# A change to a kernel

A Trainium2 kernel in Tile for eight cores. Each change is traced through the code before it is run; then its result is given, and at the end why.

## The inputs

From the reference program:

~~~python
kernel_name = 'mk_adaln_d1_jaxref_r8_7c14a1'
~~~

The reference program's inputs, by name, type and shape, before any split over the cores:

~~~text
L0_attn_x: bfloat16 [8, 512, 128]
L0_attn_A: bfloat16 [64, 64]
L0_attn_Bw: bfloat16 [64, 128]
L0_attn_Bb: bfloat16 [64]
L0_attn_Cw: bfloat16 [128, 64]
L0_attn_Cb: bfloat16 [128]
L0_attn_Dw: bfloat16 [128, 128]
L0_attn_Db: bfloat16 [128]
L0_attn_W_ih: bfloat16 [384, 128]
L0_attn_b_ih: bfloat16 [384]
L0_attn_W_hh: bfloat16 [384, 128]
L0_attn_b_hh: bfloat16 [384]
L0_attn_proj_w: bfloat16 [128, 128]
L0_attn_proj_b: bfloat16 [128]
L0_attn_gate_w: bfloat16 [2, 128]
L0_attn_gate_b: bfloat16 [2]
L0_ffn_gate_w: bfloat16 [8, 128]
L0_ffn_w1: bfloat16 [8, 128, 512]
L0_ffn_b1: bfloat16 [8, 512]
L0_ffn_w2: bfloat16 [8, 512, 128]
L0_ffn_b2: bfloat16 [8, 128]
L0_c: bfloat16 [8, 128]
L0_wmod: bfloat16 [128, 768]
~~~

## The kernel

This version passes the check below.

~~~python
from contextlib import ExitStack
from concourse import mybir
import concourse.bass as bass
from concourse.masks import make_identity
F32 = mybir.dt.float32
BF = mybir.dt.bfloat16
F16 = mybir.dt.float16
I32 = mybir.dt.int32
AF = mybir.ActivationFunctionType
ALU = mybir.AluOpType
AX = mybir.AxisListType
ET = mybir.EngineType
CORES = ("core_a", "core_b", "hbm")
T = 512
D = 128
NG = 13
WU = 64
C = 8
NJ = 32
TOL_G = 2.0 ** -5
TOL_S = 2.0 ** -4
def input_shard_spec():
    return {"L0_attn_x": (CORES, None, None), "L0_c": (CORES, None)}
def kernel(tc, ins, outs):
    nc = tc.nc
    out = outs[0]
    g = lambda n: ins["L0_attn_" + n]
    te, ve, se, gp, sy = nc.tensor, nc.vector, nc.scalar, nc.gpsimd, nc.sync
    with ExitStack() as ctx:
        cp = ctx.enter_context(tc.tile_pool(name="const", bufs=1))
        wk = ctx.enter_context(tc.tile_pool(name="work", bufs=2))
        pp = ctx.enter_context(tc.tile_pool(name="psum", bufs=1, space=bass.MemoryType.PSUM))
        def bank(tag, shape, dt=F32):
            return pp.tile(shape, dt, name=tag, tag=tag)
        def toks(i, off=0):
            lo = off + 256 * (i // 2) + i % 2
            return slice(lo, lo + 255, 2)
        def load(eng, name, shape, src):
            t = cp.tile(shape, BF, name=name)
            dst = t[:].rearrange("p (a b) d -> p a (b d)", b=2) if name == "x" else t[:]
            eng.dma_start(out=dst, in_=src)
            return t
        eps = cp.tile([128, 1], F32, name="eps")
        ve.memset(eps[:], 1e-5)
        tiny = cp.tile([128, 1], F32, name="tiny")
        se.activation(tiny[:], eps[:], AF.Ln)
        x = load(sy, "x", [128, 4, D], ins["L0_attn_x"][0].rearrange("(a p b) d -> p a b d", p=128, b=2).rearrange("p a b d -> p a (b d)"))
        wmod = load(gp, "wmod", [128, 768], ins["L0_wmod"][:, :])
        wih = load(se, "wih", [128, 3, D], g("W_ih")[:, :].rearrange("(c p) d -> p c d", p=128))
        ccol = load(sy, "ccol", [128, 1], ins["L0_c"][0].unsqueeze(1))
        whh = load(se, "whh", [128, 3, D], g("W_hh")[:, :].rearrange("(c p) d -> p c d", p=128))
        bih = load(sy, "bih", [1, 384], g("b_ih")[:].unsqueeze(0))
        bhh = load(sy, "bhh", [1, 384], g("b_hh")[:].unsqueeze(0))
        sBw = load(sy, "sBw", [64, D], g("Bw")[:, :])
        sA = load(sy, "sA", [64, 2, 64], g("A")[:, :].unsqueeze(1).to_broadcast([64, 2, 64]))
        bbr = load(sy, "bbr", [1, 2, 64], g("Bb")[:].unsqueeze(0).unsqueeze(0).to_broadcast([1, 2, 64]))
        idb = cp.tile([128, 128], BF, name="idb")
        make_identity(nc, idb[:])
        sDw = load(sy, "sDw", [128, D], g("Dw")[:, :])
        sPw = load(sy, "sPw", [128, D], g("proj_w")[:, :])
        sCw = load(sy, "sCw", [128, 2, 64], g("Cw")[:, :].unsqueeze(1).to_broadcast([128, 2, 64]))
        sgw = load(sy, "sgw", [2, D], g("gate_w")[:, :])
        cbr = load(sy, "cbr", [1, D], g("Cb")[:].unsqueeze(0))
        dbr = load(sy, "dbr", [1, D], g("Db")[:].unsqueeze(0))
        pbr = load(sy, "pbr", [1, D], g("proj_b")[:].unsqueeze(0))
        gbr = load(sy, "gbr", [1, 2], g("gate_b")[:].unsqueeze(0))
        fgw = load(sy, "fgw", [8, D], ins["L0_ffn_gate_w"][:, :])
        b1r = load(sy, "b1r", [32, D], ins["L0_ffn_b1"][:, :].rearrange("e (c p) -> (e c) p", p=128))
        b2r = load(sy, "b2r", [8, D], ins["L0_ffn_b2"][:, :])
        w2 = load(sy, "w2", [128, 32, D], ins["L0_ffn_w2"][:, :, :].rearrange("e (c p) h -> p (e c) h", p=128))
        w1 = load(sy, "w1", [128, 8, 512], ins["L0_ffn_w1"][:, :, :].rearrange("e h f -> h e f"))
        order = tc.manual_schedule(engines={ET.PE, ET.Activation, ET.DVE, ET.Pool})
        order.__enter__()
        ones = cp.tile([1, D], BF, name="ones")
        gp.memset(ones[:], 1.0)
        idh = cp.tile([128, 128], F16, name="idh")
        gp.tensor_copy(idh[:], idb[:])
        atb = cp.tile([128, 128], BF, name="atb")
        gp.memset(atb[:], 0.0)
        bxp = cp.tile([128, WU + 256], F16, name="bxp")
        gp.memset(bxp[0:64, 0:WU], 0.0)
        G = [cp.tile([128, T + 1], F16, name=f"G{i}") for i in range(2)]
        for t_ in G:
            gp.memset(t_[:, 0:1], 0.0)
        GL = G[(NG - 1) % 2]
        INJ = cp.tile([128, 4, 4, 128], F16, name="INJ")
        zer = cp.tile([128, 4, 128], F16, name="zer")
        gp.memset(zer[:], 0.0)
        hT = cp.tile([128, T], F16, name="hT")
        wihT = cp.tile([128, 3, D], BF, name="wihT")
        whhT = cp.tile([128, 3, D], BF, name="whhT")
        bwT = cp.tile([128, 64], BF, name="bwT")
        cwT = cp.tile([128, D], F16, name="cwT")
        dwT = cp.tile([128, D], F16, name="dwT")
        pwT = cp.tile([128, D], F16, name="pwT")
        gwT = cp.tile([128, 2], BF, name="gwT")
        fgT = cp.tile([128, 8], F32, name="fgT")
        b1T = cp.tile([128, 32], F32, name="b1T")
        modc = cp.tile([128, 4], F32, name="modc")
        bcol = cp.tile([128, 5], F32, name="bcol")
        gab = cp.tile([128, 2, D], F32, name="gab")
        gaB, gbB = gab[:, 0, :], gab[:, 1, :]
        gx = cp.tile([128, 4, 2], F32, name="gx")
        ybr = cp.tile([1, 2, D], F16, name="ybr")
        w2g = cp.tile([128, 32, D], BF, name="w2g")
        b2g = cp.tile([8, D], F16, name="b2g")
        S = cp.tile([128, 256], F16, name="S")
        Sw = cp.tile([128, NJ], F16, name="Sw")
        Shi = cp.tile([128, 256], BF, name="Shi")
        Slo = cp.tile([128, 256], BF, name="Slo")
        st = cp.tile([128, 4, 6], F32, name="st")
        mv = cp.tile([128, 4, 2], F32, name="mv")
        sd = cp.tile([128, 4], F32, name="sd")
        rs = cp.tile([128, 4], F32, name="rs")
        xn = cp.tile([128, 4, D], F16, name="xn")
        csb = cp.tile([128, 128], F16, name="csb")
        cc_ = cp.tile([128, 3], F32, name="cc_")
        for i in range(4):
            ve.bn_stats(st[:, i, :], x[:, i, :])
        ve.tensor_scalar(cc_[:, 0:1], ccol[:], -80.0, None, ALU.max)
        for i in range(4):
            ve.bn_aggr(mv[:, i, :], st[:, i, :])
        se.activation(cc_[:, 1:2], cc_[:, 0:1], AF.Exp, scale=-1.0)
        se.activation(sd[:], mv[:, :, 1], AF.Ln, bias=eps[:])
        se.activation(rs[:], sd[:], AF.Exp, scale=-0.5)
        ve.tensor_scalar(cc_[:, 1:2], cc_[:, 1:2], 1.0, None, ALU.add)
        ve.reciprocal(cc_[:, 2:3], cc_[:, 1:2])
        ve.tensor_scalar(csb[:], ccol[:].to_broadcast([128, 128]), cc_[:, 2:3], None, ALU.mult)
        se.activation(tiny[:], eps[:], AF.Silu)
        mcp = bank("X0", [128, 16])
        wtp = bank("ZA", [128, 3, D], BF)
        xtp = bank("ZB", [128, T], F16)
        for k in range(3):
            te.matmul(mcp[:, 4 + k:5 + k], bih[:, k * D:(k + 1) * D], ones[:, 0:1], start=True, stop=k == 2)
            if k < 2:
                te.matmul(mcp[:, 4 + k:5 + k], bhh[:, k * D:(k + 1) * D], ones[:, 0:1], start=False, stop=True)
        te.matmul(mcp[:, 7:8], bhh[:, 256:384], ones[:, 0:1], start=True, stop=True)
        for k in range(3):
            te.transpose(wtp[:, k, :], wih[:, k, :], idb[:])
        for k, j in enumerate((1, 0, 4, 3)):
            te.matmul(mcp[:, k:k + 1], wmod[:, j * D:(j + 1) * D], csb[:, 0:1], start=True, stop=True)
        te.matmul(mcp[:, 8:9], bbr[:].rearrange("o a b -> o (a b)"), ones[:, 0:1], start=True, stop=True)
        for i in range(4):
            ve.tensor_scalar(xn[:, i, :], x[:, i, :], mv[:, i, 0:1], rs[:, i:i + 1], ALU.subtract, ALU.mult)
            te.transpose(xtp[:, i * D:(i + 1) * D], xn[:, i, :], idh[:])
        se.copy(wihT[:], wtp[:])
        ve.tensor_copy(modc[:], mcp[:, 0:4])
        ve.tensor_copy(bcol[:], mcp[:, 4:9])
        ve.tensor_scalar(modc[:, 0:4:2], modc[:, 0:4:2], 1.0, None, ALU.add)
        ve.tensor_scalar(bcol[:, 3:4], bcol[:, 3:4], 0.5, None, ALU.mult)
        ile = lambda ap: ap.rearrange("d (q p) -> d p q", q=2)
        two = lambda ap: ap.rearrange("d (p q) -> d p q", q=2)
        ve.tensor_scalar(two(hT[:, 0:256]), ile(xtp[:, 0:256]), modc[:, 0:1], modc[:, 1:2], ALU.mult, ALU.add)
        se.activation(two(hT[:, 256:512]), ile(xtp[:, 256:512]), AF.Identity, bias=modc[:, 1:2], scale=modc[:, 0:1])
        ve.tensor_scalar(INJ[:, :, 0, :], zer[:], bcol[:, 3:4], None, ALU.add)
        stp = bank("s1", [128, 128], BF)
        te.transpose(stp[:, 0:64], sA[:].rearrange("m a k -> m (a k)"), idb[0:64, 0:64])
        te.transpose(stp[:, 64:128], sBw[:], idb[0:64, 0:64])
        for h in range(2):
            hs_ = slice(256 * h, 256 * h + 256)
            for k, tag in ((0, "X1"), (1, "X2"), (2, "X3")):
                ip = bank(tag, [128, 256])
                te.matmul(ip[:], wihT[:, k, :], hT[:, hs_], start=True, stop=True)
                dst = INJ[:, 2 * h:2 * h + 2, k + 1, :]
                src = ip[:].rearrange("p (s t) -> p s t", s=2)
                if k == 1:
                    ve.tensor_scalar(dst, src, bcol[:, k:k + 1], None, ALU.add)
                else:
                    se.activation(dst, src, AF.Identity, bias=bcol[:, k:k + 1])
            if h == 0:
                ve.tensor_copy(bwT[:], stp[:, 64:128])
                bp = bank("s0", [128, WU + 256])
                te.matmul(bp[0:64, 0:256], bwT[:], hT[:, 0:256], start=True, stop=True)
            else:
                te.matmul(bp[64:128, :], bwT[:], hT[:, 256 - WU:512], start=True, stop=True)
        ve.tensor_copy(atb[0:64, 0:64], stp[0:64, 0:64])
        ve.tensor_copy(atb[64:128, 64:128], stp[64:128, 0:64])
        se.activation(bxp[0:64, WU:], bp[0:64, 0:256], AF.Identity, bias=bcol[0:64, 4:5])
        ve.tensor_scalar(bxp[64:128, :], bp[64:128, :], bcol[64:128, 4:5], None, ALU.add)
        wtq = bank("ZA", [128, 3, D], BF)
        for k in range(3):
            te.transpose(wtq[:, k, :], whh[:, k, :], idb[:])
        se.copy(whhT[:, 0:2, :], wtq[:, 0:2, :])
        se.mul(whhT[:, 2, :], wtq[:, 2, :], 0.5)
        state = [None]
        step_no = [-WU]
        live = {}
        def ssm_pe():
            s = step_no[0]
            if s >= C:
                return
            p = bank(f"s{s % 2}", [128, NJ])
            i0 = WU + s
            te.matmul(p[:], idh[:], bxp[:, i0:i0 + 8 * (NJ - 1) + 1:8], start=True, stop=state[0] is None)
            if state[0] is not None:
                te.matmul(p[:], atb[:], state[0], start=False, stop=True)
            live["p"] = p
        def ssm_act():
            s = step_no[0]
            if s >= C:
                return
            step_no[0] += 1
            if s >= 0:
                o = S[:, s:s + 8 * (NJ - 1) + 1:8]
            elif s == -1:
                o = Sw[:]
            else:
                o = wk.tile([128, NJ], F16, name="ss")[:]
            se.activation(o, live["p"][:], AF.Silu)
            state[0] = o
        X = [bank(f"X{j}", [128, 2, 128]) for j in range(4)]
        Z = [bank(z_, [128, 4, 128]) for z_ in ("ZA", "ZB")]
        U = {}
        NU = 4 * NG
        def unit(u):
            if u not in U:
                k, j = u // 4, u % 4
                U[u] = {q: wk.tile([128, 128], F16, name=f"{q}{j}")[:] for q in ("tr", "tz", "z", "zc", "pm", "nn", "b")}
            return U[u]
        def zr(u, q):
            return Z[u % 2][:, 2 * ((u % 4) // 2) + q, :]
        def pe_inj(u):
            if 4 <= u < NU:
                te.matmul(X[u % 4][:], idh[:], INJ[:, u % 4, 0:2, :], start=True, stop=False, skip_group_check=True)
        def pe_w(u):
            if 4 <= u < NU:
                k, j = u // 4, u % 4
                hp = G[(k - 1) % 2][:, 128 * j:128 * j + 128]
                te.matmul(X[j][:, 1, :], whhT[:, 0, :], hp, start=False, stop=False, skip_group_check=True)
                te.matmul(X[j][:, 0, :], whhT[:, 2, :], hp, start=False, stop=True, skip_group_check=True)
                te.matmul(zr(u, 0), idh[:], INJ[:, j, 2, :], start=True, stop=False, skip_group_check=True)
                te.matmul(zr(u, 0), whhT[:, 1, :], hp, start=False, stop=True, skip_group_check=True)
        def act_rz(u):
            if u < NU:
                j, t_ = u % 4, unit(u)
                se.activation(t_["tr"], X[j][:, 1, :] if u >= 4 else INJ[:, j, 1, :], AF.Tanh, scale=0.5)
                se.activation(t_["tz"], zr(u, 0) if u >= 4 else INJ[:, j, 2, :], AF.Tanh, scale=0.5)
        def pool_z(u):
            if u < NU:
                t_ = unit(u)
                gp.tensor_scalar(t_["zc"], t_["tz"], -0.5, 0.5, ALU.mult, ALU.add)
                gp.tensor_scalar(t_["z"], t_["tz"], 0.5, 0.5, ALU.mult, ALU.add)
        def dve_pm(u):
            if u < NU:
                j, t_ = u % 4, unit(u)
                ve.scalar_tensor_tensor(t_["pm"], t_["tr"], 1.0, X[j][:, 0, :] if u >= 4 else INJ[:, j, 0, :], ALU.add, ALU.mult)
        def pe_pm(u):
            if u < NU:
                te.matmul(zr(u, 1), idh[:], INJ[:, u % 4, 3, :], start=True, stop=False, skip_group_check=True)
                te.matmul(zr(u, 1), idh[:], unit(u)["pm"], start=False, stop=True, skip_group_check=True)
        def act_n(u):
            if u < NU:
                se.activation(unit(u)["nn"], zr(u, 1), AF.Tanh)
        def dve_b(u):
            if 0 <= u:
                t_ = unit(u)
                ve.tensor_tensor(t_["b"], t_["zc"], t_["nn"], ALU.mult)
        def dve_scan(u):
            if 0 <= u:
                k, j = u // 4, u % 4
                dst, t_, lo = G[k % 2], unit(u), 128 * j
                ve.tensor_tensor_scan(dst[:, lo + 1:lo + 129], t_["z"], t_["b"], 0.0 if j == 0 else dst[:, lo:lo + 1], ALU.mult, ALU.add)
        extra = {}
        def later(n, f):
            extra.setdefault(n, []).append(f)
        mb = cp.tile([128, 256], F32, name="mb")
        ab = cp.tile([128, 256], F32, name="ab")
        tw = cp.tile([128, 426], BF, name="tw")
        nw = cp.tile([128, 192], F16, name="nw")
        idf = cp.tile([128, 128], F32, name="idf")
        w8 = cp.tile([128, 8], F32, name="w8")
        oneb = cp.tile([128, 1], BF, name="oneb")
        nid = nw[:, 64:192]
        def prep_a():
            p = bank("s0", [128, 256])
            te.matmul(p[:, 0:128], csb[:], wmod[:, 256:384], start=True, stop=True)
            te.matmul(p[:, 128:256], csb[:], wmod[:, 640:768], start=True, stop=True)
            se.copy(mb[:], p[:])
        def prep_b():
            p = bank("s1", [128, 512], BF)
            te.transpose(p[:, 0:128], sCw[:].rearrange("f a s -> f (a s)"), idb[:])
            te.transpose(p[:, 128:256], sDw[:], idb[:])
            te.transpose(p[:, 256:384], sPw[:], idb[:])
            te.transpose(p[:, 384:386], sgw[:], idb[0:2, 0:2])
            te.transpose(p[:, 386:394], fgw[:], idb[0:8, 0:8])
            te.transpose(p[:, 394:426], b1r[:], idb[0:32, 0:32])
            se.copy(tw[:], p[:, 0:426])
        def prep_c():
            p = bank("s0", [128, 4, 2])
            for i in range(4):
                te.matmul(p[:, i, :], hT[:, toks(i)], gwT[:], start=True, stop=False)
                te.matmul(p[:, i, :], ones[:], gbr[:], start=False, stop=True)
            live["gt"] = wk.tile([128, 4, 2], F32, name="gt")
            se.activation(live["gt"][:], p[:], AF.Tanh, scale=0.5)
        pool_jobs = [
            lambda: gp.tensor_scalar(ab[:], mb[:], -1.0, 0.25, ALU.mult, ALU.max),
            lambda: ve.tensor_tensor(ab[:], mb[:], ab[:], ALU.max),
            lambda: gp.tensor_scalar(mb[:], mb[:], 0.0, 2.0, ALU.is_ge, ALU.mult),
            lambda: gp.tensor_scalar(mb[:], mb[:], -1.0, None, ALU.add),
            lambda: gp.tensor_tensor(gab[:].rearrange("p a d -> p (a d)"), mb[:], ab[:], ALU.mult),
            lambda: gp.tensor_copy(gwT[:], tw[:, 384:386]),
            lambda: gp.tensor_tensor(cwT[:], tw[:, 0:128], gaB, ALU.mult),
            lambda: gp.tensor_tensor(dwT[:], tw[:, 128:256], gaB, ALU.mult),
            lambda: gp.tensor_tensor(pwT[:], tw[:, 256:384], gaB, ALU.mult),
            lambda: gp.tensor_copy(fgT[:], tw[:, 386:394]),
            lambda: gp.tensor_copy(b1T[:], tw[:, 394:426]),
            lambda: gp.tensor_tensor(cd[:], cbr[:], dbr[:], ALU.add),
            lambda: gp.tensor_tensor(ybr[:, 0, :], cd[:], gab[0:1, 0, :], ALU.mult),
            lambda: gp.tensor_tensor(ybr[:, 1, :], pbr[:], gab[0:1, 0, :], ALU.mult),
            lambda: gp.tensor_tensor(b2g[:], b2r[:], gab[0:8, 1, :], ALU.mult),
            lambda: gp.memset(nw[:], 0.0),
            lambda: gp.tensor_scalar(nid, idh[:], -1.0, None, ALU.mult),
            lambda: gp.tensor_copy(idf[:], idb[:]),
            lambda: [gp.memset(w8[:, e:e + 1], float(8 - e)) for e in range(8)],
            lambda: gp.memset(oneb[:], 1.0),
            lambda: gp.tensor_scalar(gx[:], live["gt"][:], 0.5, 0.5, ALU.mult, ALU.add),
        ]
        cd = cp.tile([1, D], F32, name="cd")
        later(5, prep_a)
        later(9, prep_b)
        for q, f in enumerate(pool_jobs):
            later(12 + q + (q > 0) + (q > 1), f)
        later(24, prep_c)
        def split_s():
            gp.tensor_copy(Shi[:], S[:])
            gp.tensor_tensor(Slo[:], S[:], Shi[:], ALU.subtract)
        okt = cp.tile([128, 3], F32, name="okt")
        okb = cp.tile([128, 3], BF, name="okb")
        junk = cp.tile([128, 256], F16, name="junk")
        def seams():
            dsp = bank("s1", [128, NJ])
            te.matmul(dsp[:], idh[:], Sw[:], start=True, stop=False, skip_group_check=True)
            te.matmul(dsp[:, 1:NJ], nid, S[:, 7:8 * (NJ - 1):8], start=False, stop=False, skip_group_check=True)
            te.matmul(dsp[:, 0:1], nw[:, 0:128], S[:, 255:256], start=False, stop=True, skip_group_check=True)
            se.activation(junk[:, 0:NJ], dsp[:], AF.Square, scale=1.0 / TOL_S, accum_out=okt[:, 2:3])
        def change(h):
            a_, b_ = G[(NG - 2) % 2], G[(NG - 1) % 2]
            p = live.setdefault("chg", None) or bank("s0", [128, T])
            live["chg"] = p
            sl = slice(1 + 256 * h, 257 + 256 * h)
            te.matmul(p[:, 256 * h:256 * h + 256], idh[:], a_[:, sl], start=True, stop=False, skip_group_check=True)
            te.matmul(p[:, 256 * h:256 * h + 256], nid, b_[:, sl], start=False, stop=True, skip_group_check=True)
        def measure():
            for h in range(2):
                se.activation(junk[:], live["chg"][:, 256 * h:256 * h + 256], AF.Square, scale=1.0 / TOL_G, accum_out=okt[:, h:h + 1])
            gp.tensor_scalar(okb[:], okt[:], 1.0, None, ALU.is_le)
        act_rz(0)
        pool_z(0)
        act_rz(1)
        pool_z(1)
        act_rz(2)
        pool_z(2)
        for n in range(-2, NU):
            dve_b(n)
            dve_pm(n + 2)
            pe_pm(n + 2)
            ssm_pe()
            if n + 3 >= 3:
                act_rz(n + 3)
                pool_z(n + 3)
            act_n(n + 2)
            ssm_act()
            dve_scan(n)
            pe_w(n + 4)
            pe_inj(n + 6)
            for f in extra.get(n, []):
                f()
            if n % 2 == 1:
                ssm_pe()
                ssm_act()
            if n == 4 * (NG - 2) + 1:
                pass
            if step_no[0] == C:
                step_no[0] += 1
                split_s()
                seams()
            if n == 4 * (NG - 1) - 1:
                change(0)
                change(1)
                measure()
        assert step_no[0] > C
        order.__exit__(None, None, None)
        tot = bank("s1", [1, 1])
        for q in range(3):
            te.matmul(tot[:], okb[:, q:q + 1], oneb[:], start=q == 0, stop=q == 2)
        flag = cp.tile([1, 1], I32, name="flag")
        se.copy(flag[:], tot[:])
        fr = nc.values_load(flag[0:1, 0:1], min_val=0, max_val=384)
        with tc.If(fr < 384):
            fb = cp
            bxf = fb.tile([64, T], F32, name="bxf")
            pb = bank("s0", [64, T])
            te.matmul(pb[:], bwT[:], hT[:], start=True, stop=True)
            ve.tensor_scalar(bxf[:], pb[:], bcol[0:64, 4:5], None, ALU.add)
            atf = fb.tile([64, 64], F32, name="atf")
            ve.tensor_copy(atf[:], atb[0:64, 0:64])
            wf = fb.tile([128, 3, D], F32, name="wf")
            ve.tensor_copy(wf[:], whhT[:])
            IC = fb.tile([128, 4, T], F16, name="IC")
            for q in range(4):
                ve.tensor_copy(IC[:, q, :].rearrange("p (s t) -> p s t", s=4), INJ[:, :, q, :])
            hs = fb.tile([64, 1], F32, name="hs")
            ve.memset(hs[:], 0.0)
            hr = fb.tile([128, 1], F32, name="hr")
            ve.memset(hr[:], 0.0)
            Sf = fb.tile([64, T], F32, name="Sf")
            with tc.For_i(0, T) as t:
                at = bass.ds(t, 1)
                cin = fb.tile([128, 4], F32, name="cin")
                ve.tensor_copy(cin[:], IC[:, :, at].rearrange("p a o -> p (a o)"))
                bx1 = fb.tile([64, 1], F32, name="bx1")
                ve.tensor_copy(bx1[:], bxf[:, at])
                pu = bank("s1", [64, 1])
                te.matmul(pu[:], atf[:], hs[:], start=True, stop=True)
                pg = bank("X0", [128, 4])
                for k in range(3):
                    te.matmul(pg[:, k:k + 1], wf[:, k, :], hr[:], start=True, stop=True)
                se.activation(hs[:], pu[:], AF.Silu, bias=bx1[:])
                ve.tensor_copy(Sf[:, at], hs[:])
                pre = fb.tile([128, 3], F32, name="pre")
                ve.tensor_tensor(pre[:, 0:1], pg[:, 0:1], cin[:, 1:2], ALU.add)
                ve.tensor_tensor(pre[:, 1:2], pg[:, 1:2], cin[:, 2:3], ALU.add)
                ve.tensor_tensor(pre[:, 2:3], pg[:, 2:3], cin[:, 0:1], ALU.add)
                tg = fb.tile([128, 2], F32, name="tg")
                se.activation(tg[:], pre[:, 0:2], AF.Tanh, scale=0.5)
                nv = fb.tile([128, 1], F32, name="nv")
                ve.scalar_tensor_tensor(nv[:], tg[:, 0:1], 1.0, pre[:, 2:3], ALU.add, ALU.mult)
                nt = fb.tile([128, 1], F32, name="nt")
                se.activation(nt[:], nv[:], AF.Tanh, bias=cin[:, 3:4])
                zz = fb.tile([128, 1], F32, name="zz")
                ve.tensor_scalar(zz[:], tg[:, 1:2], 0.5, 0.5, ALU.mult, ALU.add)
                df = fb.tile([128, 1], F32, name="df")
                ve.tensor_tensor(df[:], hr[:], nt[:], ALU.subtract)
                ve.scalar_tensor_tensor(hr[:], df[:], zz[:], nt[:], ALU.mult, ALU.add)
                ve.tensor_copy(GL[:, bass.ds(t + 1, 1)], hr[:])
            fhi = fb.tile([64, T], BF, name="fhi")
            ve.tensor_copy(fhi[:], Sf[:])
            flo = fb.tile([64, T], BF, name="flo")
            ve.tensor_tensor(flo[:], Sf[:], fhi[:], ALU.subtract)
            for o, i_ in ((Shi, fhi), (Slo, flo)):
                ve.tensor_copy(o[0:64, :], i_[:, 0:256])
                sy.dma_start(out=o[64:128, :], in_=i_[:, 256:512])
        x1 = cp.tile([128, 4, D], F32, name="x1")
        xn2 = cp.tile([128, 4, D], F32, name="xn2")
        h2f = cp.tile([128, T], F32, name="h2f")
        h2b = cp.tile([128, T], BF, name="h2b")
        selw = cp.tile([128, 4, 8], F32, name="selw")
        sel16 = cp.tile([128, 4, 8], F16, name="sel16")
        acc = cp.tile([128, 4, D], F32, name="acc")
        mine = cp.tile([128, 4, D], BF, name="mine")
        every = [cp.tile([128, 8, 256], BF, name=f"every{q}") for q in range(2)]
        se.activation(tiny[:], eps[:], AF.Ln)
        y1 = [bank("ZA", [128, 2, D]), bank("X3", [128, 2, D])]
        y2 = bank("ZB", [128, 4, D])
        for q in range(2):
            te.matmul(y1[q][:], ones[:], ybr[:, 0:1, :].to_broadcast([1, 2, D]), start=True, stop=False, skip_group_check=True)
        te.matmul(y2[:], ones[:], ybr[:, 1:2, :].to_broadcast([1, 4, D]), start=True, stop=False, skip_group_check=True)
        s2 = cp.tile([128, 4, 6], F32, name="s2")
        m2 = cp.tile([128, 4, 2], F32, name="m2")
        d2 = cp.tile([128, 4], F32, name="d2")
        r2 = cp.tile([128, 4], F32, name="r2")
        for e in range(8):
            gp.tensor_tensor(w2g[:, 4 * e:4 * e + 4, :], w2[:, 4 * e:4 * e + 4, :],
                             gbB.unsqueeze(1).to_broadcast([128, 4, D]), ALU.mult)
        for i in range(4):
            hf = i // 2
            rows = slice(64 * hf, 64 * hf + 64)
            te.matmul(y1[i // 2][:, i % 2, :], hT[:, toks(i)], dwT[:], start=False, stop=False, skip_group_check=True)
            te.matmul(y1[i // 2][:, i % 2, :], Shi[rows, i % 2:256:2], cwT[rows, :], start=False, stop=False, skip_group_check=True)
            te.matmul(y1[i // 2][:, i % 2, :], Slo[rows, i % 2:256:2], cwT[rows, :], start=False, stop=True, skip_group_check=True)
        t1s = cp.tile([128, 4, D], F32, name="t1s")
        for i in range(4):
            ve.scalar_tensor_tensor(t1s[:, i, :], y1[i // 2][:, i % 2, :], gx[:, i, 0:1], x[:, i, :], ALU.mult, ALU.add)
        for i in range(4):
            te.matmul(y2[:, i, :], GL[:, toks(i, 1)], pwT[:], start=False, stop=True, skip_group_check=True)
        h2p = [bank("X0", [128, 256]), bank("X1", [128, 256])]
        for hf in range(2):
            for i in (2 * hf, 2 * hf + 1):
                ve.scalar_tensor_tensor(x1[:, i, :], y2[:, i, :], gx[:, i, 1:2], t1s[:, i, :], ALU.mult, ALU.add)
                ve.bn_stats(s2[:, i, :], x1[:, i, :])
                ve.bn_aggr(m2[:, i, :], s2[:, i, :])
            hh = slice(2 * hf, 2 * hf + 2)
            se.activation(d2[:, hh], m2[:, hh, 1], AF.Ln, bias=eps[:])
            se.activation(r2[:, hh], d2[:, hh], AF.Exp, scale=-0.5)
            for q, i in enumerate((2 * hf, 2 * hf + 1)):
                ve.tensor_scalar(xn2[:, i, :], x1[:, i, :], m2[:, i, 0:1], r2[:, i:i + 1], ALU.subtract, ALU.mult)
                te.transpose(h2p[hf][:, q * D:(q + 1) * D], xn2[:, i, :], idf[:])
            sl = slice(hf * 256, hf * 256 + 256)
            se.activation(h2b[:, sl], h2p[hf][:], AF.Identity, bias=modc[:, 3:4], scale=modc[:, 2:3])
            ve.tensor_scalar(h2f[:, sl], h2p[hf][:], modc[:, 2:3], modc[:, 3:4], ALU.mult, ALU.add)
        def gating(hf):
            hh = slice(2 * hf, 2 * hf + 2)
            t8 = lambda nm: cp.tile([128, 2, 8], F32, name=f"{nm}{hf}")
            t1_ = lambda nm: cp.tile([128, 2], F32, name=f"{nm}{hf}")
            bc = lambda v: v[:].unsqueeze(2).to_broadcast([128, 2, 8])
            lp = bank("X3", [128, 2, 8])
            for q in range(2):
                i = 2 * hf + q
                te.matmul(lp[:, q, :], h2f[:, i * D:(i + 1) * D], fgT[:], start=True, stop=True)
            mx, sm, ew, em = (t1_(q) for q in ("mx", "sm", "ew", "em"))
            dl, ex, eq, oh = (t8(q) for q in ("dl", "ex", "eq", "oh"))
            ve.tensor_reduce(mx[:], lp[:], AX.X, ALU.max)
            ve.tensor_tensor(dl[:], lp[:], bc(mx), ALU.subtract)
            se.activation(ex[:], dl[:], AF.Exp)
            ve.scalar_tensor_tensor(eq[:], dl[:], 0.0, w8[:].unsqueeze(1).to_broadcast([128, 2, 8]), ALU.is_ge, ALU.mult)
            ve.tensor_reduce(em[:], eq[:], AX.X, ALU.max)
            ve.tensor_tensor(oh[:], eq[:], bc(em), ALU.is_equal)
            ve.tensor_reduce(sm[:], ex[:], AX.X, ALU.add)
            ve.reciprocal(ew[:], sm[:])
            ve.tensor_tensor(selw[:, hh, :], oh[:], bc(ew), ALU.mult)
            gp.tensor_copy(sel16[:, hh, :], selw[:, hh, :])
            swp = bank("X3", [8, 256], F16)
            for q in range(2):
                te.transpose(swp[:, q * D:(q + 1) * D], sel16[:, 2 * hf + q, :], idh[:])
            swT = cp.tile([8, 256], F16, name=f"swT{hf}")
            ve.tensor_copy(swT[:], swp[:])
            b2p = bank("X3", [128, 2, D])
            for q in range(2):
                te.matmul(b2p[:, q, :], swT[:, q * D:(q + 1) * D], b2g[:], start=True, stop=True)
            ve.tensor_tensor(acc[:, hh, :], b2p[:], x1[:, hh, :], ALU.add)
        nev = [0]
        def expert(hf, e):
            sl = slice(hf * 256, hf * 256 + 256)
            hid = wk.tile([128, 4, 256], BF, name="hid", bufs=3)
            for c in range(4):
                u = bank(("X0", "X1", "X2", "s0", "s1")[nev[0] % 5], [128, 256])
                te.matmul(u[:], w1[:, e, c * D:(c + 1) * D], h2b[:, sl], start=True, stop=True)
                col = b1T[:, 4 * e + c:4 * e + c + 1]
                if nev[0] % 3 == 2:
                    ve.tensor_scalar(hid[:, c, :], u[:], col, 0.0, ALU.add, ALU.max)
                else:
                    se.activation(hid[:, c, :], u[:], AF.Relu, bias=col)
                nev[0] += 1
            o = bank(("ZA", "ZB")[e % 2], [128, 2, D])
            for q in range(2):
                i = 2 * hf + q
                for c in range(4):
                    te.matmul(o[:, q, :], hid[:, c, q * D:(q + 1) * D], w2g[:, 4 * e + c, :], start=c == 0, stop=c == 3)
                dst = mine if e == 7 else acc
                ve.scalar_tensor_tensor(dst[:, i, :], o[:, q, :], selw[:, i, e:e + 1], acc[:, i, :], ALU.mult, ALU.add)
        for hf in range(2):
            gating(hf)
            for e in range(8):
                expert(hf, e)
            with tc.collective(replica_groups=[list(range(8))], shared_outs=[every[hf][:]], sems=1) as cc:
                (recv,) = cc.sems
                cc.remote_dma_broadcast_einops(every[hf][:], mine[:, 2 * hf:2 * hf + 2, :].rearrange("p n d -> p (n d)"),
                                               remote_sem=recv, repeat="R p f -> S p R f")
                cc.wait_inc(recv, 16, acquire=[every[hf][:]])
            sy.dma_start(out=out[:, hf * 256:hf * 256 + 256, :].rearrange("r (p n) d -> p r (n d)", p=128),
                         in_=every[hf][:])
~~~

## The check

Each version is built for the chip and then run in the instruction-level simulator with its race detector on. The run must end, and the outputs must be finite and agree with the reference within bounds. A version can fail by a data race, a semaphore race, a deadlock, NaN or inf, wrong values, a read of memory that it has not written, or a refusal by the build. The simulator fills memory that was never written with NaN and refuses most reads of bytes that still belong to an earlier tile. Tile gives a tile its slot at its first write; tiles of one tag take their slots in the order in which the code first writes them, while other ready work may be reordered; a deadlock over slots is found when the kernel is built. The race detector takes semaphore waits and drains, with what follows from them, as order. Queue order serves between TensorE's matmuls and transposes, except in the row-tile case below; on another engine it does not order a compute instruction's write after an earlier compute instruction's read, whatever the distance. It also counts as data races, when nothing orders them, two engines on one PSUM bank and 32-partition quadrant, reads included; two matmuls from different row tiles of one tiling mode into one bank and quadrant; and two Pool instructions in which different Q7 cores both read or both write the same 16 partitions, the cores being counted from each operand's start partition. A wait on an engine's compute instruction covers its earlier compute instructions. Most reads of SBUF or PSUM bytes last written under another tensor's name are refused, padding included.

## Change 1, to the kernel above

~~~diff
--- before.py
+++ after.py
@@ -228,12 +228,19 @@
                 hp = G[(k - 1) % 2][:, 128 * j:128 * j + 128]
                 te.matmul(X[j][:, 1, :], whhT[:, 0, :], hp, start=False, stop=False, skip_group_check=True)
                 te.matmul(X[j][:, 0, :], whhT[:, 2, :], hp, start=False, stop=True, skip_group_check=True)
+        def pe_wz(u):
+            if 4 <= u < NU:
+                k, j = u // 4, u % 4
+                hp = G[(k - 1) % 2][:, 128 * j:128 * j + 128]
                 te.matmul(zr(u, 0), idh[:], INJ[:, j, 2, :], start=True, stop=False, skip_group_check=True)
                 te.matmul(zr(u, 0), whhT[:, 1, :], hp, start=False, stop=True, skip_group_check=True)
-        def act_rz(u):
+        def act_r(u):
             if u < NU:
                 j, t_ = u % 4, unit(u)
                 se.activation(t_["tr"], X[j][:, 1, :] if u >= 4 else INJ[:, j, 1, :], AF.Tanh, scale=0.5)
+        def act_z(u):
+            if u < NU:
+                j, t_ = u % 4, unit(u)
                 se.activation(t_["tz"], zr(u, 0) if u >= 4 else INJ[:, j, 2, :], AF.Tanh, scale=0.5)
         def pool_z(u):
             if u < NU:
@@ -344,33 +351,35 @@
             for h in range(2):
                 se.activation(junk[:], live["chg"][:, 256 * h:256 * h + 256], AF.Square, scale=1.0 / TOL_G, accum_out=okt[:, h:h + 1])
             gp.tensor_scalar(okb[:], okt[:], 1.0, None, ALU.is_le)
-        act_rz(0)
-        pool_z(0)
-        act_rz(1)
-        pool_z(1)
-        act_rz(2)
-        pool_z(2)
+        for u in range(3):
+            act_r(u)
+            act_z(u)
+            pool_z(u)
         for n in range(-2, NU):
             dve_b(n)
             dve_pm(n + 2)
             pe_pm(n + 2)
+            if n >= 0:
+                act_r(n + 3)
+            if "second" in live:
+                live.pop("second")
+                ssm_act()
             ssm_pe()
-            if n + 3 >= 3:
-                act_rz(n + 3)
+            if n >= 0:
+                act_z(n + 3)
                 pool_z(n + 3)
             act_n(n + 2)
             ssm_act()
             dve_scan(n)
             pe_w(n + 4)
+            if n % 3 == 1 or n < 4:
+                ssm_pe()
+                live["second"] = True
+            pe_wz(n + 4)
             pe_inj(n + 6)
             for f in extra.get(n, []):
                 f()
-            if n % 2 == 1:
-                ssm_pe()
-                ssm_act()
-            if n == 4 * (NG - 2) + 1:
-                pass
-            if step_no[0] == C:
+            if step_no[0] == C and "second" not in live:
                 step_no[0] += 1
                 split_s()
                 seams()
@@ -379,6 +388,9 @@
                 change(1)
                 measure()
         assert step_no[0] > C
+        for e in range(8):
+            gp.tensor_tensor(w2g[:, 4 * e:4 * e + 4, :], w2[:, 4 * e:4 * e + 4, :],
+                             gbB.unsqueeze(1).to_broadcast([128, 4, D]), ALU.mult)
         order.__exit__(None, None, None)
         tot = bank("s1", [1, 1])
         for q in range(3):
@@ -459,9 +471,6 @@
         m2 = cp.tile([128, 4, 2], F32, name="m2")
         d2 = cp.tile([128, 4], F32, name="d2")
         r2 = cp.tile([128, 4], F32, name="r2")
-        for e in range(8):
-            gp.tensor_tensor(w2g[:, 4 * e:4 * e + 4, :], w2[:, 4 * e:4 * e + 4, :],
-                             gbB.unsqueeze(1).to_broadcast([128, 4, D]), ALU.mult)
         for i in range(4):
             hf = i // 2
             rows = slice(64 * hf, 64 * hf + 64)
~~~

### Trace

**Step 1. The diff in order.**
- Hunk 1a: `pe_w` is split. `pe_w(u)` keeps the two matmuls into `X[j]`, and the new `pe_wz(u)` takes the two into `zr(u, 0)` (banks ZA, ZB).
- Hunk 1b: `act_rz` becomes `act_r` (reads `X[j][:, 1, :]`, writes `tr`) and `act_z` (reads `zr(u, 0)`, writes `tz`).
- Hunk 2a: the prologue becomes a loop over u = 0, 1, 2.
- Hunk 2b: in the main loop `act_r(n + 3)` moves ahead of `ssm_pe`. A second SSM step is issued when `n % 3 == 1 or n < 4`, with its `ssm_act` deferred to the next trip through `live["second"]`. It formerly ran on odd n. Tags s0 and s1 are touched.
- Hunk 2c: the `split_s`/`seams` trigger gains `"second" not in live`.
- Hunks 3 and 4: the eight Pool multiplies into `w2g` move from after the fallback to before `order.__exit__`.

**Step 2. The split of `pe_w` and `act_rz`.** Does a Z read or write now come in a wrong order? At n = 4 the PE order is `pe_pm(6)` (Z[0], slot q = 1), SSM, `pe_w(8)` (X[0]), SSM, `pe_wz(8)` (Z[0], slot 0), `pe_inj(10)` (X[2]). `pe_wz(8)` uses `start=True` in Z[0], which clears that bank's bits, but the `pe_pm(6)` group ended earlier in program order, and the Trainium skill's PSUM page says matmuls complete in program order. Cleared bits leave data in place, so `act_n(6)` still reads its sum. `act_z(8)` comes at n = 5, after `pe_wz(8)`. `pe_pm(8)` comes at n = 6, after that. The semaphores between ACT and PE on the bank come from Tile's bank tracking.

**Step 3. X banks.** `act_r(n + 3)` at n = 4 reads X[3], completed by `pe_w(7)` at n = 3. `pe_inj(10)` at n = 4 overwrites X[2], whose readers are `act_r(6)` at n = 3 and `dve_pm(6)` at the top of n = 4. Both precede it in the code. The prologue covers u = 0..2, and the loop's `n >= 0` gives u = 3 onward, so no unit is lost or repeated.

**Step 4. Deferred SSM step, first trips.** `step_no` starts at -64.
- n = -2: PE s = -64 (tag s0), act gives -63; PE s = -63 (s1), pending.
- n = -1: act gives -62; PE s = -62 (s0), act gives -61; PE s = -61 (s1), pending.

Each `ssm_pe` runs after the previous `ssm_act` has set `state[0]` and advanced `step_no`, so parity and state agree. `live["p"]` is not replaced while a step is pending.

**Step 5. Can a helper take s0 or s1 while a step is pending?** That would put the helper's ACT read ahead of the pending `ssm_act`, a slot cycle. A trip ends pending when n < 4 or n % 3 == 1. `prep_a` runs at n = 5 (5 % 3 = 2), `prep_b` at 9 (remainder 0), `prep_c` at 24 (remainder 0), `change` at 47 (remainder 2). None of them is pending, so no cycle arises there.

**Step 6. When does the SSM finish?** Trips -2..3 are six trips of two PE steps: 12. Trip 4 (4 % 3 = 1) makes 14. Trips 5..46 are 42 trips in groups of (1, 1, 2): 14 × 4 = 56, total 70. The 70th step is s = -64 + 69 = 5, pending at the end of n = 46.
- n = 47: the pending act sets `step_no` to 6; PE s = 6 and act set it to 7. No second step.
- n = 48: PE s = 7, act sets it to 8 = C; 48 % 3 = 0, so nothing is pending.

So `split_s()` and `seams()` run at n = 48. In the version before, one step on even n and two on odd n gave 3 per pair; 72 steps took 24 pairs, ending at n = 45.

**Step 7. Does anything rely on `seams` coming before n = 47?** The trigger `if n == 4 * (NG - 1) - 1:` is n = 47 and calls `change(0)`, `change(1)`, `measure()`. `measure` writes `okt[:, h:h + 1]` for h = 0, 1, then issues `gp.tensor_scalar(okb[:], okt[:], 1.0, None, ALU.is_le)`, which reads all three columns. Column 2 has one writer, `accum_out=okt[:, 2:3]` in `seams`. Formerly that was traced at n = 45, ahead of the read. Now it is traced at n = 48, after the read.

**Step 8. Is column 2 written otherwise?** `okt = cp.tile([128, 3], F32, name="okt")` has no memset, and the const pool gives the name its own slot. The three lines naming `okt` are this tile call, `seams` and `measure`. Tile derives dependencies from traced order, so the later `seams` becomes a write after the read; it cannot be pulled ahead. The Pool instruction at n = 47 therefore reads 128 fp32 words never written, which hold NaN. The comparison would likely turn NaN into 0 and send the kernel into the fallback, so the final output might even be finite; the read itself is still of unwritten memory.

**Step 9. Remaining places.** At n = 47 the s = 6 step used s0 and its act precedes `change` on s0; s = 7 uses s1, then `seams` uses s1 after its act. `change` still compares G[1] (k = 11, complete after `dve_scan(47)`) with G[0] (k = 10). At n = 49 `ssm_pe` returns at once and `second` is set, then popped at n = 50, where `ssm_act` returns. `assert step_no[0] > C` holds with 9.

**Step 10. The moved `w2g` multiplies.** `w2` arrives by DMA and `gab` by a pool job at n = 12 + 4 + 2 = 18, both before. All operands are in SBUF, which Pool may reach, and the readers in `expert` come later.

**Step 11. Weighing.** The split and the deferral hold. The slower SSM pace moves `seams` past `measure`, so a read of the never-written `okt[:, 2:3]` is certain on every schedule. The forecast is a failure by an unwritten read; NaN reported as such is the nearest alternative.

Verdict before the run: it reads memory that it has not written, or goes out of bounds (chance of passing: 4 in 100).

### Result

The version read memory that it had not written, or went out of bounds.

~~~text
concourse.bass_interp.WorkerFailure: Worker process crashed during simulation: 1 (exit code 1), 2 (exit code 1), 3 (exit code 1), 4 (exit code 1), 5 (exit code 1), 6 (exit code 1), 7 (exit code 1), 8 (exit code 1)
Worker 1 raised RuntimeError: Attempt to read data for sbuf tensor okt_301 (id: 76) accessed memory that's partially uninitialized
(The other workers' errors are in this exception's `raised`, and on stderr.)
~~~

## Trying a fix

Steps 7 and 8 found this fault: `okt_301`, the partially uninitialized tensor, is `okt`, whose column 2 only `seams` writes, at n = 48, after the Pool comparison of n = 47. The comparison must follow both writers; after the loop it does at any SSM pace.

~~~diff
--- before.py
+++ after.py
@@ -351,5 +351,4 @@
             for h in range(2):
                 se.activation(junk[:], live["chg"][:, 256 * h:256 * h + 256], AF.Square, scale=1.0 / TOL_G, accum_out=okt[:, h:h + 1])
-            gp.tensor_scalar(okb[:], okt[:], 1.0, None, ALU.is_le)
         for u in range(3):
             act_r(u)
@@ -389,4 +388,5 @@
                 measure()
         assert step_no[0] > C
+        gp.tensor_scalar(okb[:], okt[:], 1.0, None, ALU.is_le)
         for e in range(8):
             gp.tensor_tensor(w2g[:, 4 * e:4 * e + 4, :], w2[:, 4 * e:4 * e + 4, :],
~~~

All three columns of `okt` are written in traced order before the moved comparison, and `tot` still reads `okb` afterwards. No tile or bank is added. `seams` now reuses `junk` after `measure`, and takes s1 after the s = 7 activation while `change` holds s0, so no slot cycle appears. The remaining risk is a fault of the deferred SSM steps or the moved `w2g` multiplies that the early stop hid; the recount shows none. Chance of passing: 90 in 100.

The patched version passed the check.

The run confirms, in the simulator (the patched version was not run on a chip), that the patch cures the fault. It gives up only the comparison's place at n = 47; the split, the deferral and the moved multiplies stay, though no run tested them one by one. "at any SSM pace" is too wide: a pace too slow for `assert step_no[0] > C` stops the build. No other place needs mending.

## Why change 1 failed

The rule, which comes from the code and the message, is that a full-width read like this comparison's needs every column's writer traced before it; Tile takes order from the trace. Only the old pace, with `seams` at n = 45, protected these lines.

A chip raises no such refusal (not run): leftover SBUF bytes would decide the seam flag. A small leftover skips that guard; a large one starts the fallback. Final values could still be right.

The trace in hindsight. The forecast of the failure was right. Steps 6 and 7 decided it, and their counts hold. Step 8 is false in a count: "The three lines naming `okt`" are four, the tile call, the `accum_out` in `seams`, and in `measure` both an `accum_out` and the `okb` comparison. Its conclusion of one writer for column 2 stands. Its remark that NaN "would likely turn" into 0 was a guess; the simulator refuses the read first. Step 5 is too wide where it says that a helper on s0 or s1 would make a slot cycle: a pending step always has odd s and so holds s1, and only a helper on s1 would wait for its activation. Its finding that no helper meets a pending step stands. The pass of the patched version, which keeps the split, the deferred step and the moved multiplies, settles in the simulator the doubts in steps 2 to 5, 9 and 10.

To carry over. When a change alters the pace of a step counter that triggers a write, recount the trip at which the trigger fires and compare it with any reader pinned to a fixed trip number.
